# A change to a kernel

A Trainium2 kernel in raw Bass. Each change is traced through the code before it is run; then its result is given, and at the end why.

## The inputs

From the reference program:

~~~python
kernel_name = 'mk_adj_resnorm_d2_adj_r2_be4c98'
~~~

The reference program's inputs, by name, type and shape:

~~~text
x: float32 [64, 128, 512]
adj: float32 [128, 128]
L0_gnn_bias: float32 [128]
L1_gnn_W_lang: float32 [512, 512]
L1_gnn_W_grav: float32 [512, 512]
L1_gnn_W_V: float32 [512, 512]
L1_gnn_W_O: float32 [512, 512]
L1_gnn_gate_logit: float32 []
L1_gnn_log_sigma: float32 []
~~~

## The kernel

This version passes the check below. Parts that the changes do not touch are left out, as marked.

~~~python
import math
from contextlib import ExitStack
import concourse.bass as bass
from concourse import mybir
F32 = mybir.dt.float32
F16 = mybir.dt.float16
BF16 = mybir.dt.bfloat16
I32 = mybir.dt.int32
ALU = mybir.AluOpType
ACT = mybir.ActivationFunctionType
AX = mybir.AxisListType
P = 128
EXPONENT = 0x7F800000
def wait(eng, sem, value):
    if not isinstance(value, int) or value > 0:
        eng.wait_ge(sem, value)
def build(nc, x, adj, bias, wlT, wgT, wv, woT, gate, log_sigma, out):
    B, L, NODES = x.shape
    assert L == P and NODES % P == 0
    KB = NODES // P
    GB = 4
    NG = B // GB
    K_NEAR = max(int(NODES * 0.3), 1)
    ROUNDS = 1
    FIRST_GUESS, COUNTS, TARGET = 0.525, 3, K_NEAR - 4.0
    STEP = 1.0 / (0.3476 * (NODES - 1))
    CB = 4
    NC = B // CB
    LG = P // CB
    CL = L // LG
# ... lines 31 to 33 left out
    X_HAT = 2.0 ** 12
    S_SCALE = 1.0 / (X_HAT * X_HAT * B)
    X_UP, W_UP, A_UP, H_UP, K_UP = 2.0 ** 13, 2.0 ** 14, 2.0 ** 12, 1.0, 2.0 ** 14
    XW_DOWN, U_DOWN, VO_DOWN, V_DOWN = 2.0 ** -17, 2.0 ** -8, 2.0 ** -22, 2.0 ** -8
    M_DOWN, HALF_DOWN = 2.0 ** -16, 2.0 ** -6
# ... lines 39 to 41 left out
    TAKEN, SELF, PAD, ABOVE = -1e30, -2e30, -3e30, 1e20
# ... lines 43 to 46 left out
    with ExitStack() as ctx:
# ... lines 48 to 50 left out
            return ctx.enter_context(nc.semaphore(name))
        bank01 = [ctx.enter_context(nc.psum_tensor(f"bank{i}", [P, 512], F32)) for i in range(2)]
# ... lines 53 to 59 stand in the diff
        ident_up = sb("ident_up", [P, P], F16)
        rn_dram = nc.dram_tensor("rn_dram", [P, GB], F32, kind="Internal").ap()
# ... lines 62 to 83 left out
        up = sb("up", [P, 8])
# ... lines 85 to 88 left out
        top8 = sb("top8", [P, 2, 8])
# ... lines 90 to 96 left out
        extra_f = sb("extra_f", [1, 2])
        extra_i = sb("extra_i", [1, 4], I32)
# ... lines 99 to 105 left out
        cf = sb("cf", [P, 8, GB])
        KIB = 1024
        arena = sb("arena", [P, 198 * KIB // 4])
        def at(start, free, dt=F32):
            size = (2 if dt == F16 else 4)
            n = 1
            for d in free:
                n *= d
            flat = arena[:, start // 4:(start + n * size) // 4]
            if dt == F16:
                flat = flat.bitcast(F16)
            if len(free) == 1:
                return flat
            names = "abcd"[:len(free)]
            spec = f"p ({' '.join(names)}) -> p {' '.join(names)}"
            return flat.rearrange(spec, **dict(zip(names, free)))
# ... lines 122 to 126 left out
        S = at(176 * KIB, [KB, NODES])
        work = at(184 * KIB, [KB, NODES + 8])
# ... lines 129 to 141 left out
        first_x = at(128 * KIB, [GB, NODES])
        first_x_h = at(136 * KIB, [GB, NODES], F16)
        first_x_l = at(140 * KIB, [GB, NODES], F16)
# ... lines 145 to 147 left out
        A = work[:, :, 0:NODES]
        squares = at(176 * KIB, [KB, NODES])
        squares2 = at(144 * KIB, [KB, NODES])
        vo_h = [at(k * KIB, [KB, NODES], F16) for k in (144, 152)]
        vo_l = [at(k * KIB, [KB, NODES], F16) for k in (148, 156)]
# ... lines 153 to 155 left out
        cross = rinv_rep
        tally = at(193 * KIB - KIB // 2, [2, NODES])
        xg = [at(0, [GB, NODES]), at(176 * KIB, [GB, NODES])]
        x_h = at(8 * KIB, [GB, NODES], F16)
        x_l = at(12 * KIB, [GB, NODES], F16)
        xw_h = at(16 * KIB, [GB, KB, P], F16)
        xw_l = at(20 * KIB, [GB, KB, P], F16)
        y = at(24 * KIB, [GB, NODES])
        h = [at(32 * KIB, [GB, NODES]), at(40 * KIB, [GB, NODES])]
        hT = [at(k * KIB, [2 * KB, GB, P], F16) for k in (160, 48)]
# ... lines 166 to 170 left out
        HALF = GB // 2
# ... lines 172 to 178 left out
        diag_l, diag_g, dev, a_l, e_g, a_g, k_g, k_mix, rn_row = (
# ... lines 180 to 185 left out
        names = """consts_made picks_made const_steps small_in
            first_half sq_ready half_summed ssum_ready nrm_ps nrm_in nrm_ready rinv_made rinv_ready spread_ps xn_ready xn_h_ready xn_l_ready gram_ps cross_out gram_full
            S_ready S_turned work_ready work_23_ready pick_steps need_ready most_ready var_ready deviation_ready more_steps0 more_steps1 rank_made A_ready
            w_in0 w_in1 w_in2 w_in3 magn_ready magn_x magn_all_ready magn_root scale_steps scale_ready
            adj_parts x_biased w_scaled wn_ps wn_h_ready wn_rest wn_out m_ps u_out vo_out vo_magn_ready vo_turned vo_root vo_steps w_h_ready w_l_ready vo_ps
            deg_ps deg_steps deg_in deg_root dinv_ready dinv_ps d_ready an_h_ready an_l_ready an_f
            col_exp col_steps
            x_in0 x_in1 x_h_ready x_l_ready xw_ps xw_h_ready xw_l_ready mix_ps mixed y_ready stats_ready
            ln1_var ln1_log ln1_exp ln1_steps ln1_ready h_ready hh_ready hl_ready hT_in hT_ps hT_h_ready hT_l_ready
            zl_ps zl_h_ready zl_l_ready zg_ps zg_h_ready zg_l_ready
            gl_ps gg_ps half_l_ps half_g_ps half_l_h_ready half_g_h_ready half_l_l_ready half_g_l_ready nl_in nl_log nl_exp nl_steps r_ready dg_ready
            dev_ready rn_out rn_in hk_ready e_ready graph_steps cf_steps cf_ready k_ready kg_ready cl_ready
            v_ps v_h_ready v_l_ready kT_ps kT_h_ready kT_l_ready kT_in out_ps y2_ready
# ... lines 199 to 201 left out
        def three(pe, dst, ah, al, bh, bl, start, stop):
            pe.matmul(dst, ah, bh, start=start, stop=False)
            pe.matmul(dst, ah, bl, start=False, stop=False)
            return pe.matmul(dst, al, bh, start=False, stop=stop)
        def per_item(c):
            return c.unsqueeze(2).broadcast_to([P, GB, P])
# ... lines 208 to 212 left out
        def _(sp):
            for half in range(2):
                mine = slice(half * CL // 2, (half + 1) * CL // 2)
# ... lines 216 to 283 left out
        def _(pool):
# ... lines 285 to 318 left out
            def low(dst, raw, hi, pieces, done):
                n = dst.shape[1]
                for i in range(pieces):
                    mine = slice(i * n // pieces, (i + 1) * n // pieces)
                    last = pool.tensor_tensor(dst[:, mine, :], raw[:, mine, :], hi[:, mine, :], ALU.subtract)
# ... lines 324 to 330 left out
            pool.tensor_tensor(adj_l[:], adj_sb[:], adj_h[:], ALU.subtract).then_inc(s["adj_parts"], 1)
# ... lines 332 to 336 left out
            def upper_low(n, i):
                pool.wait_ge(s["w_h_ready"], 3 + n)
                pool.wait_ge(s["w_l_ready"], 2 + n)
                low(u_l[i], u_raw[i], u_h[i], BLOCKS // 2, s["w_l_ready"])
            def residual(g, slot, b):
                wait(pool, s["mixed"], g * GB - GB + (b + 1))
                pool.tensor_tensor(y[:, b, :], y[:, b, :], xg[slot][:, b, :], ALU.add).then_inc(s["y_ready"], 1)
            def low_h(g, slot, b):
                pool.wait_ge(s["hh_ready"], g * GB - GB + (b + 1))
                pool.tensor_tensor(h_l[:, b, :], h[slot][:, b, :], h_h[:, b, :], ALU.subtract).then_inc(s["hl_ready"], 1)
# ... lines 347 to 368 stand in the diff
            def keep_warm(n):
# ... lines 370 to 374 left out
            def item_sums(c, slot):
                pe.wait_ge(s["ssum_ready"], c + 1)
                wait(pe, s["nrm_in"], c)
                for k in range(KB):
                    mm = pe.matmul(bank[7][:, k * CB:(k + 1) * CB], ssum[slot][:, k * P:(k + 1) * P], item_of[:],
                                   start=True, stop=True)
                mm.then_inc(s["nrm_ps"], 1)
            def spread(c, slot):
                pe.wait_ge(s["rinv_ready"], c + 1)
                wait(pe, s["xn_ready"], c * CL - CL)
                for k in range(KB):
                    mm = pe.transpose(bank[5 + slot][:, k * P:(k + 1) * P],
                                      rinv_rep[:, k, :], ident[:])
                mm.then_inc(s["spread_ps"], 1)
            def cross_product(r, xh, xl, start, stop):
                mine = slice(r * P, (r + 1) * P)
                pe.matmul(cross_ps[r], xh[:, mine], xl[:, mine], start=start, stop=stop, skip_group_check=True)
            def gram(c, rows, first=False, last=False, ts=range(CL)):
                for t in ts:
                    for r in rows:
                        o = bass.ds(c * CL + t, 1) if not isinstance(c, int) else slice(c * CL + t, c * CL + t + 1)
                        xh = xn_h[:, o, :].rearrange("p a n -> p (a n)")
                        xl = xn_l[:, o, :].rearrange("p a n -> p (a n)")
                        begin = first and t == 0
                        end = last and t == CL - 1
                        mine, right = slice(r * P, (r + 1) * P), slice((r + 1) * P, NODES)
                        if not begin or r == 0:
                            cross_product(r, xh, xl, start=(begin and r == 0), stop=(end and r == 0))
                        mm = pe.matmul(bank[r][:, 0:NODES - r * P], xh[:, mine], xh[:, r * P:], start=begin,
                                       stop=(end and r == KB - 1))
                        if begin and r:
                            cross_product(r, xh, xl, start=False, stop=False)
                        if r < KB - 1:
                            pe.matmul(bank[r][:, P:NODES - r * P], xh[:, mine], xl[:, right], start=False, stop=False)
                            mm = pe.matmul(bank[r][:, P:NODES - r * P], xl[:, mine], xh[:, right], start=False,
                                           stop=end)
                        if end:
                            mm.then_inc(s["gram_ps"], 1)
            def finish_diagonal(r):
                pe.wait_ge(s["cross_out"], r + 1)
                pe.matmul(bank[r][:, 0:P], ident[:], cross[:, r, :], start=False, stop=False, skip_group_check=True)
                pe.matmul(bank[r][:, 0:P], cross[:, r, :], ident[:], start=False, stop=True,
                          skip_group_check=True).then_inc(s["gram_full"], 1)
            def turn(dst, i, j):
                return pe.transpose(dst, S[:, i, j * P:(j + 1) * P], ident[:])
# ... lines 420 to 448 left out
            for c in range(NC - 2, NC):
                if c + 1 < NC:
# ... lines 451 to 458 stand in the diff
            turn(bank[5][:, P:2 * P], 1, 2).then_inc(s["S_turned"], 1)
            turn(bank[6][:, 0:P], 0, 3)
            turn(bank[6][:, P:2 * P], 1, 3).then_inc(s["S_turned"], 1)
            def needs_along(pair):
                pe.wait_ge(s["need_ready"], pair + 1)
# ... lines 464 to 480 stand in the diff
                dst = bank[b] if to is None else to
                for k in range(KB):
                    mm = three(pe, dst[:, k * P:(k + 1) * P],
# ... lines 484 to 506 stand in the diff
                pe.wait_ge(s["scale_ready"], 4)
                wait(pe, s["wn_out"], n - 1)
                for k in range(KB):
# ... lines 510 to 515 stand in the diff
                          skip_group_check=True).then_inc(s["wn_rest"], 1)
            u_bank = [[bank[4 + d] for d in range(KB)], [bank[d] for d in range(KB)]]
# ... lines 518 to 524 stand in the diff
                    mm = three(pe, u_bank[i][d][:, 0:NODES - d * P],
                               wn_h[i][:, j, d * P:(d + 1) * P], wn_l[i][:, j, d * P:(d + 1) * P],
                               wn_h[i][:, j, d * P:], wn_l[i][:, j, d * P:], start=(j == 0), stop=(j == KB - 1))
                mm.then_inc(s["m_ps"], 1)
            def project_group(g):
                pe.wait_ge(s["x_l_ready"], g + 1)
                for b in range(GB):
                    wait(pe, s["zg_l_ready"], g * GB - GB + (b + 1))
                    project_x(g, b, x_h, x_l)
# ... lines 534 to 538 left out
            def mix_nodes(g, b, ks=range(KB)):
# ... lines 540 to 544 left out
                for k in ks:
                    if isinstance(g, int) and g == 0 and b == 0:
                        pe.wait_ge(s["an_l_ready"], k + 1)
                    mm = three(pe, bank[b][:], xw_h[:, b, k, :], xw_l[:, b, k, :],
# ... lines 549 to 551 left out
            def first_turn(b):
                pe.wait_ge(s["h_ready"], b + 1)
                for k in range(KB):
                    mm = pe.transpose(bank[b][:, k * P:(k + 1) * P], h[0][:, b, k * P:(k + 1) * P], ident[:])
                mm.then_inc(s["hT_ps"], 1)
            def project_z(g, slot, i, freed, done):
                for n, e in enumerate(E_ORDER):
                    wait(pe, freed[0], freed[1] + (n + 1))
                    for k in range(e + 1):
                        block = UPPER[k] + e - k
                        mm = three(pe, bank[n][:], u_h[i][:, block, :], u_l[i][:, block, :],
                                   hT_h[slot][:, k, :, :], hT_l[slot][:, k, :, :], start=(k == 0), stop=(k == e))
                    mm.then_inc(done, 1)
            def half_products(i, slot, done):
                for b in range(GB):
                    for e in range(KB):
                        mm = three(pe, bank[4 + i][:, b * P:(b + 1) * P], z_h[i][:, e, b, :], z_l[i][:, e, b, :],
# ... lines 569 to 593 left out
            def body(g, slot, has_next, has_second):
# ... lines 595 to 637 left out
                else:
                    pe.wait_ge(s["k_ready"], g + 1)
                    for b in range(GB):
                        mm = pe.transpose(bank[6][:, b * P:(b + 1) * P], k_mix[:, b, :], ident[:])
# ... lines 642 to 645 left out
            def degrees(rows):
                for i in rows:
                    pe.wait_ge(s["A_ready"], i + 1)
                    for k in range(KB):
                        mm = pe.matmul(bank[7][:, k:k + 1], A[:, i, k * P:(k + 1) * P], ones[:, 0:1],
                                       start=(i == 0 and k == 0), stop=(i == KB - 1 and k == KB - 1),
# ... lines 652 to 677 stand in the diff
            turn_weight(0, 0)
            turn_weight(0, 1)
            pe.wait_ge(s["dinv_ready"], 1)
            for k in range(KB):
                mm = pe.transpose(bank[6][:, k * P:(k + 1) * P], dinv_rep[:, k, :], ident[:])
            mm.then_inc(s["dinv_ps"], 1)
            less_high(0, 0)
            less_high(0, 1)
            turn_weight(0, 2)
# ... lines 687 to 715 left out
        def _(act):
# ... lines 717 to 766 left out
            def s_out(dst, src):
                act.activation(dst, src, ACT.Copy, scale=S_SCALE).then_inc(s["S_ready"], 1)
            def cross_out(r):
                act.wait_ge(s["gram_ps"], r + 1)
                act.wait_ge(s["spread_ps"], NC)
                act.activation(cross[:, r, :], cross_ps[r], ACT.Copy).then_inc(s["cross_out"], 1)
            act.wait_ge(s["consts_made"], 4)
            act.wait_ge(s["xn_l_ready"], (NC - SLOTS + 1) * CL)
            for n, i in enumerate((1, 0, 3)):
                act.wait_ge(s[f"w_in{i}"], 16)
                wait(act, s["magn_ready"], n)
                act.activation(squares, w_raw[i], ACT.Square, accum_out=magn[:, i:i + 1]).then_inc(s["magn_ready"], 1)
            cross_out(0)
            cross_out(1)
            act.wait_ge(s["magn_ready"], 3)
            act.wait_ge(s["xn_l_ready"], NC * CL)
            act.wait_ge(s["gram_full"], 2)
            s_out(S[:, 0, :], bank[0][:])
            s_out(S[:, 1, P:], bank[1][:, 0:NODES - P])
# ... lines 786 to 795 stand in the diff
            act.activation(squares2[:, 0, 0:P], adj_sb[:], ACT.Square,
                           accum_out=magn[:, 4:5]).then_inc(s["magn_ready"], 1)
            deviation(0)
# ... lines 799 to 801 left out
            act.activation(magn_diag[:], ident[0:8, 0:8], ACT.Copy, scale=magn_top[:]).then_inc(s["magn_root"], 1)
            def weight_high(i):
                raw = w_raw[2 + i]
                act.activation(raw, raw, ACT.Copy, scale=up[:, 2 + i:3 + i]).then_inc(s["w_scaled"], 1)
                act.wait_ge(s["w_scaled"], i + 1)
                act.activation(vo_h[i], raw, ACT.Copy).then_inc(s["w_h_ready"], 1)
            act.wait_ge(s["scale_ready"], 2)
            weight_high(0)
            weight_high(1)
# ... lines 811 to 829 stand in the diff
                               scale=XW_DOWN).then_inc(s["w_scaled"], 1)
                act.wait_ge(s["w_scaled"], 4 + b)
                act.activation(xw_h[:, b, :, :], first_xw[:, b, :, :], ACT.Copy).then_inc(s["xw_h_ready"], 1)
            def x_high(g, slot, loads, items):
                act.wait_ge(s[f"x_in{slot}"], loads * 16)
                wait(act, s["xw_ps"], g * GB)
                for b in items:
                    act.activation(x_h[:, b, :], xg[slot][:, b, :], ACT.Copy,
                                   scale=up[:, 5:6]).then_inc(s["x_h_ready"], 1)
            def xw_high(g, first):
                for b in range(GB):
                    act.wait_ge(s["xw_ps"], g * GB + (b + 1))
                    act.activation(xw_h[:, b, :, :], bank[first + b][:], ACT.Copy, scale=XW_DOWN).then_inc(s["xw_h_ready"], 1)
            def add_bias(g, b):
                act.wait_ge(s["mix_ps"], g * GB + (b + 1))
                if isinstance(g, int) and g < 2:
                    wait(act, s["h_ready"], g * (b + 1))
                else:
                    act.wait_ge(s["hh_ready"], g * GB - 2 * GB + (b + 1))
                act.activation(y[:, b, :], bank[b][:], ACT.Identity, scale=c1(ALPHA_C),
                               bias=bias_c[:]).then_inc(s["mixed"], 1)
# ... lines 851 to 861 left out
            def upper_out(i, d):
                n = (1 - i) * KB
                act.wait_ge(s["m_ps"], n + d + 1)
                src = bank[d] if i else bank[4 + d]
                act.activation(u_raw[i][:, UPPER[d], :], src[:, 0:P], ACT.Copy,
                               scale=0.5 * M_DOWN).then_inc(s["u_out"], 1)
                if d < KB - 1:
                    act.activation(u_raw[i][:, UPPER[d] + 1:UPPER[d] + KB - d, :], src[:, P:NODES - d * P],
                                   ACT.Copy, scale=M_DOWN).then_inc(s["u_out"], 1)
            def upper_high(i):
                act.wait_ge(s["u_out"], (2 - i) * (2 * KB - 1))
                act.activation(u_h[i], u_raw[i], ACT.Copy).then_inc(s["w_h_ready"], 1)
            def vo_out(d):
                act.wait_ge(s["vo_ps"], d + 1)
                act.activation(vo_raw[:, d, :], bank[d][:], ACT.Copy, scale=VO_DOWN).then_inc(s["vo_out"], 1)
# ... lines 877 to 899 stand in the diff
            act.wait_ge(s["x_in0"], 16)
            act.wait_ge(s["small_in"], 64)
            x_biased(slice(0, HALF))
            for d in range(KB):
                upper_out(1, d)
            x_biased(slice(HALF, GB))
# ... lines 906 to 922 left out
            def first_roots(g, n):
                act.wait_ge(s["ln1_var"], g * 2 + (n + 1))
                mine = slice(n * HALF, (n + 1) * HALF)
# ... lines 926 to 937 left out
            def body(g, slot, has_next, has_second, has_previous, loads=0):
                def z_high(i, ps, done, n):
                    act.wait_ge(ps, g * GB + (n + 1))
                    act.activation(z_h[i][:, E_ORDER[n], :, :], bank[n][:].rearrange("p (b n) -> p b n", b=GB),
                                   ACT.Copy, scale=U_DOWN).then_inc(done, 1)
                def half_high(i, src, ready, done):
                    act.wait_ge(ready, g + 1)
                    act.activation(half_h[i], src, ACT.Copy, scale=HALF_DOWN).then_inc(done, 1)
# ... lines 946 to 951 stand in the diff
                    xw_high(g + 1, 0)
                if isinstance(g, int) and g == 0:
                    act.wait_ge(s["w_scaled"], 4 + KB)
# ... lines 955 to 966 stand in the diff
                half_high(0, bank[4][:].rearrange("p (b n) -> p b n", b=GB), s["half_l_ps"], s["half_l_h_ready"])
                log_exp(g, nl, s["nl_in"], s["nl_log"], s["nl_exp"])
                if has_next:
# ... lines 970 to 972 left out
                wait(act, s["graph_steps"], g * 4)
                for b in range(GB):
                    ex = act.activation(e_g[:, b, :], bank[5][:, b * P:(b + 1) * P], ACT.Exp,
                                        scale=c1(KAPPA), bias=cf[:, 0, b:b + 1])
                ex.then_inc(s["e_ready"], 1)
                if has_next:
                    add_bias(g + 1, 1)
                    add_bias(g + 1, 2)
# ... lines 981 to 986 stand in the diff
                    first_roots(g + 1, 1)
                v_high(0)
# ... lines 989 to 997 stand in the diff
                    xw_high(g + 2, 4)
                if not has_next:
                    act.wait_ge(s["kT_ps"], 1)
                    act.activation(kT_h, bank[6][:].rearrange("p (b n) -> p b n", b=GB), ACT.Copy,
                                   scale=K_UP).then_inc(s["kT_h_ready"], 1)
            def hT_high(b):
                act.wait_ge(s["hT_ps"], b + 1)
                act.activation(hT_h[0][:, :, b, :], bank[b][:].rearrange("p (k n) -> p k n", k=KB),
                               ACT.Copy).then_inc(s["hT_h_ready"], 1)
# ... lines 1007 to 1040 left out
        def _(dve):
# ... lines 1042 to 1082 left out
            for c in range(1, NC):
# ... lines 1084 to 1087 left out
                if c + 1 < NC:
                    squared_norms(c + 1)
            dve.wait_ge(s["nrm_in"], NC)
            dve.tensor_reduce(magn[:, 5:6], chunk_max[:], AX.X, ALU.max).then_inc(s["magn_x"], 1)
            dve.wait_ge(s["xn_l_ready"], NC * CL)
            dve.memset(work[:, :, NODES:], PAD).then_inc(s["work_ready"], 1)
            def fill_work(r, done):
                dve.wait_ge(s["S_ready"], done)
                dve.tensor_copy(work[:, r, 0:NODES], S[:, r, :]).then_inc(s["work_ready"], 1)
# ... lines 1097 to 1109 stand in the diff
                    dve.scalar_tensor_tensor(xw_l[:, b, :, :], bank[first + b][:].rearrange("p (k n) -> p k n", k=KB),
                                             XW_DOWN, xw_h[:, b, :, :], ALU.mult,
                                             ALU.subtract).then_inc(s["xw_l_ready"], 1)
            MEAN, D, VAR, DEV, HIGH, NEED, LEFT, COUNT, PACE, T = range(10)
            C, U = T + COUNTS, T + 2 * COUNTS
            def pick(pair, n, between=lambda step: None):
                r0 = 2 * pair
# ... lines 1117 to 1193 left out
                dve.tensor_scalar(g(LEFT), g(NEED), -8.0 * ROUNDS, None, ALU.add).then_inc(ps, 1)
                n += 1
                for i in range(ROUNDS):
                    dve.wait_ge(ps, n)
                    for t in range(2):
                        dve.max(top8[:, t, :], w[t]).then_inc(ps, 1)
                    n += 2
                    dve.wait_ge(ps, n)
# ... lines 1202 to 1225 stand in the diff
                    dve.wait_ge(ms, i * 6 + 8)
                    for t in range(2):
                        dve.tensor_scalar(cut8[:, t, :], rank[:, 0:8], g(LEFT)[:, t:t + 1], PAD, ALU.is_ge, ALU.mult)
                    dve.memset(work[:, r0:r0 + 2, NODES:], PAD).then_inc(ms, 8)
                    dve.wait_ge(ms, i * 6 + 16)
                    dve.tensor_scalar(g(LEFT), g(LEFT), -8.0, None, ALU.add).then_inc(ms, 8)
                    dve.max(top8[:, 0, :], w[0])
                    dve.max(top8[:, 1, :], w[1]).then_inc(ms, 8)
# ... lines 1234 to 1251 left out
            def scales(step):
# ... lines 1253 to 1265 left out
                dve.tensor_scalar(up[:, 0:5], ipw[:, 0:5], W_UP, None, ALU.mult).then_inc(s["scale_ready"], 1)
                dve.tensor_scalar(up[:, 5:6], ipw[:, 5:6], X_UP, None, ALU.mult).then_inc(s["scale_ready"], 1)
                dve.wait_ge(s["scale_ready"], 1)
                for i in range(2):
                    dve.tensor_scalar(ident_w[i], ident[:], up[:, i:i + 1], None, ALU.mult).then_inc(s["scale_ready"], 1)
# ... lines 1271 to 1286 stand in the diff
            dve.wait_ge(s["deg_ps"], 1)
            dve.tensor_scalar(deg_m[:], bank[7][:, 0:KB], 1e-34, None, ALU.max).then_inc(s["deg_in"], 1)
# ... lines 1289 to 1332 left out
            dve.tensor_tensor(u_l[1], u_raw[1], u_h[1], ALU.subtract).then_inc(s["w_l_ready"], 1)
# ... lines 1334 to 1389 left out
            def body(g, slot, has_next, has_second, has_previous):
# ... lines 1391 to 1406 left out
                if has_previous:
                    second_stats(g - 1, 2)
                z_low(1, s["zg_h_ready"], s["zg_l_ready"], 1)
                if has_previous:
                    second_stats(g - 1, 3)
                z_low(1, s["zg_h_ready"], s["zg_l_ready"], 2)
                z_low(1, s["zg_h_ready"], s["zg_l_ready"], 3)
                if has_previous:
# ... lines 1415 to 1422 stand in the diff
                    second_norm(0)
                    second_norm(1)
                z_low(0, s["zl_h_ready"], s["zl_l_ready"], 1)
                if has_previous:
# ... lines 1427 to 1433 left out
                dve.tensor_reduce(cf[:, 1, :], diag_g, AX.X, ALU.add).then_inc(s["dg_ready"], 1)
# ... lines 1435 to 1442 stand in the diff
                dve.tensor_tensor(diag_l, gl, for_items(ident[:]), ALU.mult).then_inc(s["nl_steps"], 1)
                half_low(0, gl, s["half_l_l_ready"])
                dve.wait_ge(s["nl_steps"], g * 2 + 1)
# ... lines 1446 to 1453 stand in the diff
                def v_low(b):
                    dve.wait_ge(s["v_h_ready"], g * GB + (b + 1))
                    dve.scalar_tensor_tensor(v_l[:, b, :], bank[b][:], V_DOWN, v_h[:, b, :], ALU.mult,
                                             ALU.subtract).then_inc(s["v_l_ready"], 1)
                dve.wait_ge(s["gl_ps"], g + 1)
                dve.scalar_tensor_tensor(gl, gl, 0.0, for_items(mask[:]), ALU.max, ALU.mult).then_inc(gs, 1)
                if has_next:
# ... lines 1461 to 1465 left out
                dve.tensor_reduce(cf[:, 6, :], a_g, AX.X, ALU.add).then_inc(gs, 1)
                dve.wait_ge(gs, g * 4 + 3)
                dve.tensor_scalar(cf[:, 6, :], cf[:, 6, :], ROW_EPS, None, ALU.max).then_inc(fs, 1)
                dve.wait_ge(fs, g * 6 + 1)
                dve.reciprocal(cf[:, 6, :], cf[:, 6, :]).then_inc(fs, 1)
                dve.wait_ge(fs, g * 6 + 2)
                dve.tensor_scalar(cf[:, 7, :], cf[:, 6, :], c1(W_G), None, ALU.mult).then_inc(s["cf_ready"], 1)
# ... lines 1473 to 1480 stand in the diff
                dve.tensor_tensor(a_l, gl, rn_row.rearrange("p b n -> p (b n)").rearrange("p (n b) -> p b n", b=GB),
                                  ALU.mult).then_inc(gs, 1)
                dve.wait_ge(gs, g * 4 + 4)
                dve.tensor_reduce(cf[:, 2, :], a_l, AX.X, ALU.add).then_inc(fs, 1)
                if has_next:
                    first_stats(g + 1, 2)
                dve.wait_ge(fs, g * 6 + 3)
                dve.tensor_tensor(cf[:, 4, :], cf[:, 2, :], nl[:, 5, :], ALU.mult).then_inc(fs, 1)
# ... lines 1489 to 1500 left out
                for b in range(GB):
                    last = dve.scalar_tensor_tensor(k_mix[:, b, :], a_l[:, b, :], cf[:, 3, b:b + 1], k_g[:, b, :],
# ... lines 1503 to 1573 left out
            dve.tensor_scalar(vo_scale[:, 1:2].bitcast(I32), vo_scale[:, 0:1].bitcast(I32), EXPONENT, None,
                              ALU.bitwise_and).then_inc(vs, 1)
            dve.wait_ge(vs, 6)
            dve.reciprocal(vo_scale[:, 2:3], vo_scale[:, 1:2]).then_inc(vs, 1)
            dve.tensor_tensor(c1(BETA_C), c1(BETA_C), vo_scale[:, 1:2], ALU.mult).then_inc(cs, 1)
# ... lines 1579 to 1585 stand in the diff
                    body(j * 2 + t, t % 2, True, True, True)
            body(NG - 3, (NG - 3) % 2, True, True, True)
            body(NG - 2, (NG - 2) % 2, True, False, True)
            body(NG - 1, (NG - 1) % 2, False, False, True)
            for b in range(GB):
                second_stats(NG - 1, b)
            second_moments(NG - 1)
            second_factors(NG - 1)
# ... lines 1594 to 1618 left out
~~~

## The check

Each version is built for the chip and then run in the instruction-level simulator with its race detector on. The run must end, and the outputs must be finite and agree with the reference within bounds. A version can fail by a data race, a semaphore race, a deadlock, NaN or inf, wrong values, a read of memory that it has not written, or a refusal by the build. The simulator fills memory that was never written with NaN and refuses most reads of bytes that still belong to an earlier tile. The race detector takes semaphore waits and drains, with what follows from them, as order. Queue order serves between TensorE's matmuls and transposes, except in the row-tile case below; on another engine it does not order a compute instruction's write after an earlier compute instruction's read, whatever the distance. It also counts as data races, when nothing orders them, two engines on one PSUM bank and 32-partition quadrant, reads included; two matmuls from different row tiles of one tiling mode into one bank and quadrant; and two Pool instructions in which different Q7 cores both read or both write the same 16 partitions, the cores being counted from each operand's start partition. A wait on an engine's compute instruction covers its earlier compute instructions. Most reads of SBUF or PSUM bytes last written under another tensor's name are refused, padding included.

## Change 1, to the kernel above

~~~diff
--- before.py
+++ after.py
@@ -53,7 +53,7 @@
         pair23 = ctx.enter_context(nc.psum_tensor("pair23", [P, 2, 512], F32))
         bank = bank01 + [pair23[:, i, :] for i in range(2)]
         bank += [ctx.enter_context(nc.psum_tensor(f"bank{i}", [P, 512], F32)) for i in range(4, 8)]
-        first_bank = [bank[1], bank[2], bank[3], bank[6]]
+        first_bank = bank[0:GB]
         cross_ps = [bank[4][:, 0:P], bank[1][:, 3 * P:4 * P], bank[2][:, 2 * P:3 * P], bank[3][:, P:2 * P]]
         ident = sb("ident", [P, P])
         ones = sb("ones", [P, P])
@@ -347,22 +347,29 @@
             upper_low(1, 0)
             pool.wait_ge(s["w_h_ready"], 5)
             low(blocks(w3_l), blocks(vo_raw), blocks(w3_h), 8, s["w_l_ready"])
-            def body(g, slot, has_next):
-                if has_next:
-                    for b in range(GB - 1):
+            def x_low(g, slot, items):
+                for b in items:
+                    pool.wait_ge(s["x_h_ready"], g * GB + (b + 1))
+                    low = pool.scalar_tensor_tensor(x_l[:, b, :], xg[slot][:, b, :], up[:, 5:6], x_h[:, b, :], ALU.mult,
+                                                   ALU.subtract)
+                if items[-1] == GB - 1:
+                    low.then_inc(s["x_l_ready"], 1)
+            def body(g, slot, has_next, has_second):
+                if has_second:
+                    x_low(g + 2, slot, range(GB))
+                if has_next:
+                    for b in range(GB):
                         residual(g + 1, 1 - slot, b)
-                pool.wait_ge(s["cf_ready"], g + 1)
-                wait(pool, s["kT_in"], g * 16)
-                pool.tensor_tensor(k_g, a_g, per_item(cf[:, 7, :]), ALU.mult).then_inc(s["kg_ready"], 1)
-                if has_next:
-                    residual(g + 1, 1 - slot, 3)
                     for b in range(GB):
                         low_h(g + 1, 1 - slot, b)
-            body(0, 0, True)
-            with pool.Fori(0, NG // 2 - 1) as j:
+            x_low(1, 1, range(GB))
+            body(0, 0, True, True)
+            with pool.Fori(0, NG // 2 - 2) as j:
                 for t in (1, 2):
-                    body(j * 2 + t, t % 2, True)
-            body(NG - 1, (NG - 1) % 2, False)
+                    body(j * 2 + t, t % 2, True, True)
+            body(NG - 3, (NG - 3) % 2, True, True)
+            body(NG - 2, (NG - 2) % 2, True, False)
+            body(NG - 1, (NG - 1) % 2, False, False)
         @block.tensor
         def _(pe):
             pe.wait_ge(s["consts_made"], 1)
@@ -451,8 +458,10 @@
                     spread(c + 1, (c + 1) % 2)
                 for t in range(CL):
                     rows_01(c, c % 2, t, last=(c == NC - 1))
+            gram(0, range(2, KB), first=True)
             finish_diagonal(0)
             finish_diagonal(1)
+            gram(1, range(2, KB))
             pe.wait_ge(s["S_ready"], 2)
             turn(bank[7][:, 0:P], 0, 1).then_inc(s["S_turned"], 1)
             turn(bank[5][:, 0:P], 0, 2)
@@ -464,17 +473,17 @@
                 for t in range(2):
                     mm = pe.transpose(bank[6][0:1, t * P:(t + 1) * P], guess[:, 5, t:t + 1], ident[:])
                 mm.then_inc(s["most_ready"], 1)
-            for c in range(NC):
-                gram(c, range(2, KB), first=(c == 0), last=(c == NC - 1))
-                if c == 2:
+            for c in range(2, NC):
+                gram(c, range(2, KB), last=(c == NC - 1))
+                if c == 4:
                     pe.wait_ge(s["magn_ready"], 5)
                     pe.wait_ge(s["magn_x"], 1)
                     pe.transpose(bank[4][0:8, 0:P], magn[:], ident[:]).then_inc(s["magn_all_ready"], 1)
-                if c == 4:
+                if c == 6:
                     pe.wait_ge(s["magn_root"], 2)
                     pe.matmul(bank[4][:, 0:8], ones[0:8, :], magn_diag[:], start=True,
                               stop=True).then_inc(s["magn_all_ready"], 1)
-                if c == 9:
+                if c == 12:
                     pe.wait_ge(s["S_ready"], 5)
                     needs_along(0)
             def project_x(g, b, xh, xl, to=None):
@@ -484,23 +493,6 @@
                                xh[:, b, k * P:(k + 1) * P], xl[:, b, k * P:(k + 1) * P],
                                adj_h[:], adj_l[:], start=True, stop=True)
                 mm.then_inc(s["xw_ps"], 1)
-            finish_diagonal(2)
-            finish_diagonal(3)
-            pe.wait_ge(s["S_ready"], 6)
-            turn(bank[7][:, P:2 * P], 2, 3).then_inc(s["S_turned"], 1)
-            def first_project(b):
-                pe.wait_ge(s["adj_parts"], 3)
-                pe.wait_ge(s["x_l_ready"], 1)
-                pe.wait_ge(s["S_ready"], 7)
-                project_x(0, b, first_x_h, first_x_l, first_bank[b])
-            OUT_OF_ROW = [2, 4, 6, 7]
-            def vo_product(d):
-                pe.wait_ge(s["w_l_ready"], 2)
-                wait(pe, s["xw_h_ready"], d)
-                for f in range(KB):
-                    mm = three(pe, bank[d][:], vo_h[0][:, f, d * P:(d + 1) * P], vo_l[0][:, f, d * P:(d + 1) * P],
-                               vo_h[1][:, f, :], vo_l[1][:, f, :], start=(f == 0), stop=(f == KB - 1))
-                mm.then_inc(s["vo_ps"], 1)
             def turn_weight(i, j):
                 n = (1 - i) * KB + j
                 pe.wait_ge(s[f"w_in{i}"], 16)
@@ -510,6 +502,26 @@
                     mm = pe.matmul(bank[4 + j % 2][:, k * P:(k + 1) * P], w_raw[i][:, k, j * P:(j + 1) * P],
                                    ident_w[i], start=(k == 0), stop=(k == KB - 1), skip_group_check=True)
                 mm.then_inc(s["wn_ps"], 1)
+            turn_weight(1, 0)
+            finish_diagonal(2)
+            finish_diagonal(3)
+            turn_weight(1, 1)
+            pe.wait_ge(s["S_ready"], 6)
+            turn(bank[7][:, P:2 * P], 2, 3).then_inc(s["S_turned"], 1)
+            def first_project(b):
+                pe.wait_ge(s["adj_parts"], 3)
+                pe.wait_ge(s["x_l_ready"], 1)
+                pe.wait_ge(s["vo_out"], b + 1)
+                project_x(0, b, first_x_h, first_x_l, first_bank[b])
+            OUT_OF_ROW = [2, 4, 6, 7]
+            def vo_product(d):
+                pe.wait_ge(s["w_l_ready"], 2)
+                if d == 2:
+                    pe.wait_ge(s["S_ready"], 8)
+                for f in range(KB):
+                    mm = three(pe, bank[d][:], vo_h[0][:, f, d * P:(d + 1) * P], vo_l[0][:, f, d * P:(d + 1) * P],
+                               vo_h[1][:, f, :], vo_l[1][:, f, :], start=(f == 0), stop=(f == KB - 1))
+                mm.then_inc(s["vo_ps"], 1)
             def less_high(i, j):
                 pe.wait_ge(s["wn_h_ready"], (1 - i) * KB + j + 1)
                 pe.matmul(bank[4 + j % 2][:], ident_neg, wn_h[i][:, j, :], start=False, stop=True,
@@ -518,7 +530,7 @@
             def upper_product(i, d):
                 pe.wait_ge(s["wn_out"], (2 - i) * KB)
                 if i:
-                    pe.wait_ge(s["vo_out"], d + 1)
+                    pe.wait_ge(s["xw_h_ready"], d + 1)
                 elif d == KB - 1:
                     pe.wait_ge(s["vo_steps"], 4)
                 for j in range(KB):
@@ -652,26 +664,20 @@
                                        skip_group_check=True)
                 if rows[-1] == KB - 1:
                     mm.then_inc(s["deg_ps"], 1)
-            turn_weight(1, 0)
-            turn_weight(1, 1)
             vo_product(0)
             less_high(1, 0)
             less_high(1, 1)
-            first_project(0)
-            first_project(1)
+            vo_product(1)
             turn_weight(1, 2)
             turn_weight(1, 3)
-            pe.wait_ge(s["S_ready"], 8)
+            vo_product(2)
             degrees(range(0, 2))
-            first_project(2)
-            first_project(3)
-            vo_product(1)
             less_high(1, 2)
             less_high(1, 3)
-            vo_product(2)
-            pe.wait_ge(s["xw_h_ready"], KB)
+            vo_product(3)
             needs_along(1)
-            vo_product(3)
+            for b in range(GB):
+                first_project(b)
             for d in range(KB):
                 upper_product(1, d)
             degrees(range(2, KB))
@@ -786,10 +792,14 @@
             def deviation(pair):
                 act.wait_ge(s["var_ready"], pair + 1)
                 act.activation(guess[:, 3, :], guess[:, 3, :], ACT.Sqrt).then_inc(s["deviation_ready"], 1)
+            def fill_out(dst, src, scale=1.0):
+                act.activation(dst, src, ACT.Copy, scale=scale).then_inc(s["work_23_ready"], 1)
             act.wait_ge(s["S_turned"], 3)
             for dst, src in ((S[:, 1, 0:P], bank[7][:, 0:P]), (S[:, 2, 0:2 * P], bank[5][:, 0:2 * P]),
                              (S[:, 3, 0:2 * P], bank[6][:, 0:2 * P])):
                 act.activation(dst, src, ACT.Copy).then_inc(s["S_ready"], 1)
+            fill_out(work[:, 2, 0:2 * P], bank[5][:, 0:2 * P])
+            fill_out(work[:, 3, 0:2 * P], bank[6][:, 0:2 * P])
             act.wait_ge(s["w_in2"], 16)
             act.activation(squares2, w_raw[2], ACT.Square, accum_out=magn[:, 2:3]).then_inc(s["magn_ready"], 1)
             act.wait_ge(s["magn_ready"], 4)
@@ -811,19 +821,6 @@
             act.activation(adj_sb[:], adj_sb[:], ACT.Copy, scale=up[:, 4:5]).then_inc(s["adj_parts"], 1)
             act.wait_ge(s["adj_parts"], 1)
             act.activation(adj_h[:], adj_sb[:], ACT.Copy).then_inc(s["adj_parts"], 1)
-            act.wait_ge(s["w_in2"], 32)
-            act.activation(first_x, first_x, ACT.Copy, scale=up[:, 5:6]).then_inc(s["w_scaled"], 1)
-            cross_out(2)
-            cross_out(3)
-            act.wait_ge(s["w_scaled"], 3)
-            act.wait_ge(s["w_l_ready"], 2)
-            act.activation(first_x_h, first_x, ACT.Copy).then_inc(s["x_h_ready"], GB)
-            act.wait_ge(s["gram_full"], 3)
-            s_out(S[:, 2, 2 * P:], bank[2][:, 0:2 * P])
-            act.wait_ge(s["gram_full"], 4)
-            s_out(S[:, 3, 3 * P:], bank[3][:, 0:P])
-            act.wait_ge(s["S_turned"], 4)
-            act.activation(S[:, 3, 2 * P:3 * P], bank[7][:, P:2 * P], ACT.Copy).then_inc(s["S_ready"], 1)
             def first_xw_high(b):
                 act.wait_ge(s["xw_ps"], b + 1)
                 act.activation(first_xw[:, b, :, :], first_bank[b][:].rearrange("p (k n) -> p k n", k=KB), ACT.Copy,
@@ -877,23 +874,36 @@
                 act.wait_ge(s["vo_out"], d + 1)
                 act.activation(vo_squares[:, d, :], vo_raw[:, d, :], ACT.Square,
                                accum_out=vo_magn[:, d:d + 1]).then_inc(s["vo_magn_ready"], 1)
+            cross_out(2)
+            cross_out(3)
             turned_high(1, 0)
+            act.wait_ge(s["gram_full"], 3)
+            s_out(S[:, 2, 2 * P:], bank[2][:, 0:2 * P])
+            act.wait_ge(s["gram_full"], 4)
+            s_out(S[:, 3, 3 * P:], bank[3][:, 0:P])
+            fill_out(work[:, 2, 3 * P:NODES], bank[2][:, P:2 * P], S_SCALE)
+            act.wait_ge(s["S_turned"], 4)
+            fill_out(work[:, 3, 2 * P:3 * P], bank[7][:, P:2 * P])
+            act.activation(S[:, 3, 2 * P:3 * P], bank[7][:, P:2 * P], ACT.Copy).then_inc(s["S_ready"], 1)
             turned_high(1, 1)
-            deviation(1)
+            act.wait_ge(s["w_in2"], 32)
+            act.activation(first_x, first_x, ACT.Copy, scale=up[:, 5:6]).then_inc(s["w_scaled"], 1)
+            act.wait_ge(s["w_scaled"], 3)
+            act.wait_ge(s["w_l_ready"], 2)
+            act.activation(first_x_h, first_x, ACT.Copy).then_inc(s["x_h_ready"], GB)
             turned_low(1, 0)
             turned_low(1, 1)
-            first_xw_high(0)
-            first_xw_high(1)
+            vo_out(0)
+            deviation(1)
             turned_high(1, 2)
             turned_high(1, 3)
-            first_xw_high(2)
-            first_xw_high(3)
-            vo_out(0)
+            vo_out(1)
+            vo_out(2)
             turned_low(1, 2)
             turned_low(1, 3)
-            vo_out(1)
-            vo_out(2)
             vo_out(3)
+            for b in range(GB):
+                first_xw_high(b)
             def x_biased(items):
                 act.activation(xg[0][:, items, :], xg[0][:, items, :], ACT.Identity,
                                bias=bias_c[:]).then_inc(s["x_biased"], 1)
@@ -946,6 +956,14 @@
                 def v_high(b):
                     act.wait_ge(s["v_ps"], g * GB + (b + 1))
                     act.activation(v_h[:, b, :], bank[b][:], ACT.Copy, scale=V_DOWN).then_inc(s["v_h_ready"], 1)
+                def k_gravity():
+                    act.wait_ge(s["cf_ready"], g + 1)
+                    wait(act, s["kT_in"], g * 16)
+                    for b in range(GB):
+                        last = act.activation(k_g[:, b, :], a_g[:, b, :], ACT.Copy, scale=cf[:, 7, b:b + 1])
+                    last.then_inc(s["kg_ready"], 1)
+                if has_second and has_previous:
+                    x_high(g + 2, slot, loads, range(GB))
                 for n in range(KB):
                     z_high(1, s["zg_ps"], s["zg_h_ready"], n)
                 if not has_previous:
@@ -955,12 +973,8 @@
                     act.activation(w3_h, vo_raw, ACT.Copy).then_inc(s["w_h_ready"], 1)
                 if has_previous:
                     log_exp(g - 1, ln2, s["ln2_var"], s["ln2_log"], s["ln2_exp"])
-                if has_second and has_previous:
-                    x_high(g + 2, slot, loads, range(0, HALF))
                 for n in range(KB):
                     z_high(0, s["zl_ps"], s["zl_h_ready"], n)
-                    if has_second and has_previous and n < HALF:
-                        x_high(g + 2, slot, loads, range(HALF + n, HALF + n + 1))
                 if has_second and not has_previous:
                     x_high(g + 2, slot, loads, range(GB))
                 half_high(1, dev, s["dev_ready"], s["half_g_h_ready"])
@@ -981,6 +995,8 @@
                 if has_next:
                     first_roots(g + 1, 0)
                     add_bias(g + 1, 3)
+                k_gravity()
+                if has_next:
                     first_norm(g + 1, 1 - slot, 0)
                     first_norm(g + 1, 1 - slot, 1)
                 if has_next:
@@ -989,9 +1005,10 @@
                 if has_next:
                     act.wait_ge(s["k_ready"], g + 1)
                     act.activation(k_parts[:, 0:GB, :], k_mix, ACT.Copy, scale=K_UP).then_inc(s["kT_h_ready"], 1)
+                v_high(1)
+                if has_next:
                     first_norm(g + 1, 1 - slot, 2)
                     first_norm(g + 1, 1 - slot, 3)
-                v_high(1)
                 v_high(2)
                 v_high(3)
                 if has_second:
@@ -1097,13 +1114,6 @@
                 dve.wait_ge(s["work_ready"], 1 + 2 * r + 1)
                 dve.tensor_tensor(work[:, r, r * P:(r + 1) * P], work[:, r, r * P:(r + 1) * P], self_mark[:],
                                   ALU.add).then_inc(s["work_ready"], 1)
-            def x_low(g, slot, items):
-                for b in items:
-                    dve.wait_ge(s["x_h_ready"], g * GB + (b + 1))
-                    low = dve.scalar_tensor_tensor(x_l[:, b, :], xg[slot][:, b, :], up[:, 5:6], x_h[:, b, :], ALU.mult,
-                                                   ALU.subtract)
-                if items[-1] == GB - 1:
-                    low.then_inc(s["x_l_ready"], 1)
             def xw_low(g, first):
                 for b in range(GB):
                     dve.wait_ge(s["xw_h_ready"], g * GB + (b + 1))
@@ -1202,24 +1212,27 @@
                     dve.tensor_tensor(top8[:], top8[:], cut[:, :, 8 * i:8 * (i + 1)], ALU.add).then_inc(ps, 1)
                     dve.memset(work[:, r0:r0 + 2, NODES:], PAD).then_inc(ps, 1)
                     n += 2
-                    dve.wait_ge(ps, n)
-                    for t in range(2):
-                        dve.match_replace(w[t], top8[:, t, :], w[t], TAKEN).then_inc(ps, 1)
-                    n += 2
+                    if i < ROUNDS - 1:
+                        dve.wait_ge(ps, n)
+                        for t in range(2):
+                            dve.match_replace(w[t], top8[:, t, :], w[t], TAKEN).then_inc(ps, 1)
+                        n += 2
+                needs = bank[6][0:1, 0:2 * P]
+                found, loaded = (extra_i[0:1, 2 * pair + i:2 * pair + i + 1] for i in range(2))
                 dve.wait_ge(s["most_ready"], pair + 1)
-                needs = bank[6][0:1, 0:2 * P]
                 dve.tensor_reduce(extra_f[0:1, pair:pair + 1], needs, AX.X, ALU.max).then_inc(ps, 1)
                 n += 1
                 dve.wait_ge(ps, n)
-                dve.tensor_scalar(extra_i[0:1, 2 * pair:2 * pair + 1], extra_f[0:1, pair:pair + 1], 7.0 - 8 * ROUNDS, 8.0, ALU.add,
+                dve.tensor_scalar(found, extra_f[0:1, pair:pair + 1], 7.0 - 8 * ROUNDS, 8.0, ALU.add,
                                   ALU.max).then_inc(ps, 1)
-                n += 1
+                dve.match_replace(w[0], top8[:, 0, :], w[0], TAKEN).then_inc(ps, 1)
+                dve.wait_ge(ps, n + 1)
+                dve.tensor_scalar(loaded, found, 0xF8, None, ALU.bitwise_and).then_inc(ps, 1)
+                dve.match_replace(w[1], top8[:, 1, :], w[1], TAKEN).then_inc(ps, 1)
+                n += 4
+                dve.wait_ge(ps, n - 1)
+                extra = dve.value_load(loaded, min_val=8, max_val=K_NEAR)
                 dve.wait_ge(ps, n)
-                dve.tensor_scalar(extra_i[0:1, 2 * pair + 1:2 * pair + 2], extra_i[0:1, 2 * pair:2 * pair + 1], 0xF8, None,
-                                  ALU.bitwise_and).then_inc(ps, 1)
-                n += 1
-                dve.wait_ge(ps, n)
-                extra = dve.value_load(extra_i[0:1, 2 * pair + 1:2 * pair + 2], min_val=8, max_val=K_NEAR)
                 ms = s[f"more_steps{pair}"]
                 dve.memset(cut8[:], 0.0).then_inc(ms, 8)
                 with dve.Fori(0, extra, 8) as i:
@@ -1271,16 +1284,11 @@
             picked = pick(0, 0, scales)
             keep(0, picked)
             filled = s["work_23_ready"]
-            dve.wait_ge(s["S_ready"], 5)
             for r in range(2, KB):
-                dve.tensor_copy(work[:, r, 0:2 * P], S[:, r, 0:2 * P]).then_inc(filled, 1)
-            dve.wait_ge(s["S_ready"], 6)
-            dve.tensor_tensor(work[:, 2, 2 * P:3 * P], S[:, 2, 2 * P:3 * P], self_mark[:], ALU.add).then_inc(filled, 1)
-            dve.tensor_copy(work[:, 2, 3 * P:NODES], S[:, 2, 3 * P:]).then_inc(filled, 1)
-            dve.wait_ge(s["S_ready"], 7)
-            dve.tensor_tensor(work[:, 3, 3 * P:NODES], S[:, 3, 3 * P:], self_mark[:], ALU.add).then_inc(filled, 1)
+                mine = slice(r * P, (r + 1) * P)
+                dve.wait_ge(s["S_ready"], 4 + r)
+                dve.tensor_tensor(work[:, r, mine], S[:, r, mine], self_mark[:], ALU.add).then_inc(filled, 1)
             dve.wait_ge(s["S_ready"], 8)
-            dve.tensor_copy(work[:, 3, 2 * P:3 * P], S[:, 3, 2 * P:3 * P]).then_inc(filled, 1)
             picked = pick(1, picked)
             keep(1, picked)
             ds_ = s["deg_steps"]
@@ -1415,8 +1423,6 @@
                     second_moments(g - 1)
                 if not has_previous:
                     xw_low(g + 1, 0)
-                if has_second and has_previous:
-                    x_low(g + 2, slot, range(0, 1))
                 z_low(0, s["zl_h_ready"], s["zl_l_ready"], 0)
                 if has_previous:
                     second_factors(g - 1)
@@ -1435,8 +1441,6 @@
                 dve.wait_ge(s["dg_ready"], g * 2 + 2)
                 dve.tensor_tensor(dev, gg, per_item(cf[:, 1, :]), ALU.subtract).then_inc(s["dev_ready"], 1)
                 dve.tensor_scalar(cf[:, 0, :], cf[:, 1, :], c1(HK), None, ALU.mult).then_inc(s["hk_ready"], 1)
-                if has_second:
-                    x_low(g + 2, slot, range(1 if has_previous else 0, 2))
                 dve.wait_ge(s["half_g_h_ready"], g + 1)
                 half_low(1, dev, s["half_g_l_ready"])
                 dve.wait_ge(s["half_l_h_ready"], g + 1)
@@ -1446,8 +1450,6 @@
                 dve.tensor_reduce(nl[:, 5, :], diag_l, AX.X, ALU.add).then_inc(s["nl_steps"], 1)
                 dve.wait_ge(s["nl_steps"], g * 2 + 2)
                 dve.tensor_scalar(nl[:, 0, :], nl[:, 5, :], 2.0, 1e-18, ALU.mult, ALU.max).then_inc(s["nl_in"], 1)
-                if has_second:
-                    x_low(g + 2, slot, range(HALF, HALF + 1))
                 newton(g, nl, s["nl_exp"], s["nl_steps2"], nl[:, 3, :], 3).then_inc(s["nl_steps2"], 1)
                 dve.wait_ge(s["nl_steps2"], g * 3 + 3)
                 dve.tensor_scalar(nl[:, 5, :], nl[:, 3, :], c1(CAP_C), None, ALU.min).then_inc(s["r_ready"], 1)
@@ -1473,8 +1475,6 @@
                 if has_next:
                     first_stats(g + 1, 1)
                     first_moments(g + 1, 0)
-                if has_second:
-                    x_low(g + 2, slot, range(HALF + 1, GB))
                 if has_next:
                     first_factors(g + 1, 0)
                 dve.wait_ge(s["rn_in"], g * 16 + 16)
@@ -1579,7 +1579,6 @@
             dve.wait_ge(vs, 7)
             dve.tensor_scalar(vo_scale[:, 3:4], vo_scale[:, 2:3], W_UP, None, ALU.mult).then_inc(vs, 1)
             dve.wait_ge(cs, 10)
-            x_low(1, 1, range(GB))
             body(0, 0, True, True, False)
             with dve.Fori(0, NG // 2 - 2) as j:
                 for t in (1, 2):
~~~

### Trace

**Step 1. Inventory, in diff order.**
- `first_bank` becomes banks 0 to 3 (was 1, 2, 3, 6).
- Pool gains `x_low`, called as `x_low(1, 1, ...)` before the bodies and as `x_low(g + 2, ...)` inside them. It loses the `k_g` product, and its loop is peeled.
- PE: `gram` chunks 0 and 1 of rows 2, 3 (banks 2, 3) move around `finish_diagonal`. The magnitude work moves to c == 4 and 6, and `needs_along(0)` to c == 12.
- PE: `turn_weight(1, 0)` and `(1, 1)` (banks 4, 5) go ahead of the last diagonals. `first_project` now waits on `vo_out`, `vo_product(2)` on `S_ready` 8, and `upper_product(1, d)` on `xw_h_ready`.
- PE: the product order becomes all `vo_product`, then all `first_project`.
- ACT: `fill_out` writes rows 2, 3 of `work` from banks 5, 6, 2, 7 and increments `work_23_ready`. The setup block is reordered to match.
- ACT body: `k_gravity` is added, `x_high(g + 2)` moves to the body's start, and `v_high(1)` moves earlier.
- DVE: all `x_low` calls go, the copies into `work` go, and in `pick` the last `match_replace` is interleaved with the `found`/`loaded` steps.

**Step 2. Early use of banks 5 and 6.** `S_ready` 5 arrives before `fill_out(work[:, 3, 0:2 * P], bank[6]...)`, and `needs_along(0)` writes bank 6. Can PE write under the ACT read? At c == 4 PE runs `pe.wait_ge(s["magn_ready"], 5)`. The fifth increment is the Square of `adj_sb`, issued on ACT after both fills. A wait on it covers them, so bank 6 at c == 12 and bank 5 in `turn_weight(1, 1)` are ordered.

**Step 3. Banks 2 and 7 late.** `fill_out(work[:, 2, 3 * P:NODES], bank[2]...)` and the bank 7 fill both precede the last copy that increments `S_ready`. The count is 2 + 3 + 2 + 1 = 8. `vo_product(2)` waits for 8 before touching bank 2, and `vo_product(3)` and `degrees` (bank 7) follow it on the PE queue. That wait settles the three banks.

**Step 4. `first_project` in banks 0 to 3.** It overwrites `vo_product(b)`'s bank after `pe.wait_ge(s["vo_out"], b + 1)`, which is the ACT read of that bank. `upper_product(1, d)` then waits for `xw_h_ready` d + 1. `first_xw_high(d)` reads the bank in the activation that increments `w_scaled`, ahead of the one that increments `xw_h_ready`. Ordered.

**Step 5. `work_23_ready` total.** Before: 2 + 1 + 1 + 1 + 1 = 6 on DVE. After: two early fills and two late ones on ACT make 4, and two self marks on DVE make 6. The wait inside `pick` is left out, but the total is unchanged.

**Step 6. `pick` interleaving.** From value n, `found` brings n + 1 and `match_replace` on `w[0]` n + 2. The wait for n + 1 covers `found`. `loaded` is n + 3 and the second replace n + 4. `dve.wait_ge(ps, n - 1)` after `n += 4` is the old n + 3, so `loaded` is complete, and the next wait covers the second replace. The counts agree.

**Step 7. `x_l` reuse in the steady bodies.** Does Pool's `x_low(g + 2)` overwrite `x_l` while PE still reads it? Pool waits for `x_h_ready` (g + 2) * 4 + b + 1. ACT's `x_high` for that group first runs `wait(act, s["xw_ps"], g * GB)` with g + 2 in place of g, so project groups up to g + 1 are done. For g = 1 that is `xw_ps` 12. The chain orders the write.

**Step 8. Pool's place for `x_low(1, 1)`.** On Pool the printed order is:
- `pool.wait_ge(s["w_h_ready"], 5)`
- `low(blocks(w3_l), blocks(vo_raw), blocks(w3_h), 8, ...)`
- the new `x_low(1, 1, range(GB))`

Formerly DVE ran `x_low(1, 1, range(GB))` just before its `body(0, ...)`, with no such wait shown beside it. Who supplies the fifth `w_h_ready`? `weight_high(0)` and `(1)` give 2. `upper_high`, once for each i, gives 4, which fits `upper_low`'s wait of 3 + n. The fifth is `act.activation(w3_h, vo_raw, ACT.Copy).then_inc(s["w_h_ready"], 1)`. Since `low` reads `w3_h`, the wait has to mean that instruction.

**Step 9. Where ACT issues `w3_h`.** It stands in ACT's `body(0)`, with `has_previous` false:
- four `z_high(1, ...)`
- `if not has_previous: xw_high(g + 1, 0)`
- the `w_scaled` wait
- `w3_h`

With g = 0, `xw_high(1, 0)` runs `act.wait_ge(s["xw_ps"], 1 * GB + (b + 1))`, so its first value is 5.

**Step 10. Who raises `xw_ps` to 5.** Only `project_x` increments it. The four `first_project` calls give 4. The fifth comes from `project_group(1)`, which begins with `pe.wait_ge(s["x_l_ready"], g + 1)`, value 2. `first_project` waits for 1, the setup part for `first_x_l`. The second increment is at b = 3 of `x_low(1, 1)`, now on Pool only.

Could the setup part, partly left out, give more than 1? `low` is used on `w_l_ready` with counts of one per call (`upper_low` waits for 2 + n), so 1 is the consistent reading.

**Step 11. The cycle.** Pool holds at `w_h_ready` >= 5 (value 4). ACT holds at `xw_ps` >= 5 (value 4), ahead of `w3_h`. PE holds in `project_group(1)` at `x_l_ready` >= 2 (value 1), whichever left-out line calls it. Each waits for the next in its own program order. In the earlier version DVE raised `x_l_ready` to 2 independently of Pool's `w3_l` work. No printed line breaks the ring, and it does not depend on timing.

**Step 12. Remaining places.** `k_gravity` waits for `cf_ready` and for `kT_in`, the same two waits the Pool product had, and increments `kg_ready` once per group. `x_low` on Pool has only SBUF operands, so the ban on PSUM for GpSimd is not met. The Trainium skill does not say whether `scalar_tensor_tensor` is offered on that engine, which leaves a small chance of a refusal.

**Step 13. Weighing.** The bank moves and counts traced above close. The three-engine ring of steps 8 to 11 is certain on every schedule and comes in the first group, before any output is complete. The forecast is a hang with Pool, ACT and PE waiting on each other.

Verdict before the run: it deadlocks (chance of passing: 4 in 100).

### Result

The version was refused by the build.

~~~text
ValueError: I-650: Engine Pool is invalid for TensorScalarPtr instruction. Must be DVE. A scalar_tensor_tensor runs only on the Vector engine (DVE), and the compiler refuses the program. Use nc.vector.scalar_tensor_tensor
  line 1615, in kernel: build(nc, *args, res)
  line 283, in build: @block.gpsimd
  line 365, in _: x_low(1, 1, range(GB))
  line 353, in x_low: low = pool.scalar_tensor_tensor(x_l[:, b, :], xg[slot][:, b, :], up[:, 5:6], x_h[:, b, :], ALU.mult,
~~~

## Trying a fix

I-650 says that scalar_tensor_tensor, built as TensorScalarPtr, runs only on DVE. Line 353 is the product inside the new Pool `x_low`; line 365 is `x_low(1, 1, range(GB))`, the first call reached. The same helper serves every `x_low(g + 2, slot, range(GB))`, so moving the helper to Pool set the fault off. Step 12 left this only a small chance. The ring of steps 8 to 11 has the same origin: Pool waits for `w_h_ready` 5 before that call, while ACT's `w3_h` stands behind `xw_ps` 5, which needs `x_l_ready` 2. A repair needs a legal engine and a setup call outside that ring. Separate Pool instructions would need an fp32 scratch and would leave the ring, so DVE, with its earlier call places, cures both.

~~~diff
--- before.py
+++ after.py
@@ -348,14 +348,5 @@
             pool.wait_ge(s["w_h_ready"], 5)
             low(blocks(w3_l), blocks(vo_raw), blocks(w3_h), 8, s["w_l_ready"])
-            def x_low(g, slot, items):
-                for b in items:
-                    pool.wait_ge(s["x_h_ready"], g * GB + (b + 1))
-                    low = pool.scalar_tensor_tensor(x_l[:, b, :], xg[slot][:, b, :], up[:, 5:6], x_h[:, b, :], ALU.mult,
-                                                   ALU.subtract)
-                if items[-1] == GB - 1:
-                    low.then_inc(s["x_l_ready"], 1)
             def body(g, slot, has_next, has_second):
-                if has_second:
-                    x_low(g + 2, slot, range(GB))
                 if has_next:
                     for b in range(GB):
@@ -363,5 +354,4 @@
                     for b in range(GB):
                         low_h(g + 1, 1 - slot, b)
-            x_low(1, 1, range(GB))
             body(0, 0, True, True)
             with pool.Fori(0, NG // 2 - 2) as j:
@@ -1115,4 +1105,11 @@
                 dve.tensor_tensor(work[:, r, r * P:(r + 1) * P], work[:, r, r * P:(r + 1) * P], self_mark[:],
                                   ALU.add).then_inc(s["work_ready"], 1)
+            def x_low(g, slot, items):
+                for b in items:
+                    dve.wait_ge(s["x_h_ready"], g * GB + (b + 1))
+                    low = dve.scalar_tensor_tensor(x_l[:, b, :], xg[slot][:, b, :], up[:, 5:6], x_h[:, b, :], ALU.mult,
+                                                   ALU.subtract)
+                if items[-1] == GB - 1:
+                    low.then_inc(s["x_l_ready"], 1)
             def xw_low(g, first):
                 for b in range(GB):
@@ -1424,4 +1421,6 @@
                 if not has_previous:
                     xw_low(g + 1, 0)
+                if has_second and has_previous:
+                    x_low(g + 2, slot, range(0, 1))
                 z_low(0, s["zl_h_ready"], s["zl_l_ready"], 0)
                 if has_previous:
@@ -1442,4 +1441,6 @@
                 dve.tensor_tensor(dev, gg, per_item(cf[:, 1, :]), ALU.subtract).then_inc(s["dev_ready"], 1)
                 dve.tensor_scalar(cf[:, 0, :], cf[:, 1, :], c1(HK), None, ALU.mult).then_inc(s["hk_ready"], 1)
+                if has_second:
+                    x_low(g + 2, slot, range(1 if has_previous else 0, 2))
                 dve.wait_ge(s["half_g_h_ready"], g + 1)
                 half_low(1, dev, s["half_g_l_ready"])
@@ -1451,4 +1452,6 @@
                 dve.wait_ge(s["nl_steps"], g * 2 + 2)
                 dve.tensor_scalar(nl[:, 0, :], nl[:, 5, :], 2.0, 1e-18, ALU.mult, ALU.max).then_inc(s["nl_in"], 1)
+                if has_second:
+                    x_low(g + 2, slot, range(HALF, HALF + 1))
                 newton(g, nl, s["nl_exp"], s["nl_steps2"], nl[:, 3, :], 3).then_inc(s["nl_steps2"], 1)
                 dve.wait_ge(s["nl_steps2"], g * 3 + 3)
@@ -1476,4 +1479,6 @@
                     first_stats(g + 1, 1)
                     first_moments(g + 1, 0)
+                if has_second:
+                    x_low(g + 2, slot, range(HALF + 1, GB))
                 if has_next:
                     first_factors(g + 1, 0)
@@ -1580,4 +1585,5 @@
             dve.tensor_scalar(vo_scale[:, 3:4], vo_scale[:, 2:3], W_UP, None, ALU.mult).then_inc(vs, 1)
             dve.wait_ge(cs, 10)
+            x_low(1, 1, range(GB))
             body(0, 0, True, True, False)
             with dve.Fori(0, NG // 2 - 2) as j:
~~~

The refused instruction leaves Pool, and DVE raises `x_l_ready` once per group, as in the passing version, without waiting for `w3_l`. The early `x_high` on ACT finds `xw_ps` already served by the previous body and only makes the DVE waits easier. The risk lies in what the refusal hid: the early fills of `work`, the reordered setup, the `x_in` wait at the body's start and the moved gravity product may meet left-out lines. A pass is somewhat more likely than not. Chance of passing: 66 in 100.

The patched version passed the check.

The pass confirms that `x_low` is accepted on DVE and that the patched version ends with sound outputs; it was not run on a chip. The patch cures the fault and gives up the move of `x_low` to Pool. The rest of change 1 stays. Pool's `has_second` is left unused in its `body`. The ring of steps 8 to 11 never ran, so its cure rests on the code, and the five DVE call places, four in `body` and one before it, were not tested singly. That `xw_ps` is already served when the early `x_high` starts follows from ACT's printed lines, since `xw_high(g + 2, 4)` in the previous body waits up to the same count.

## Why change 1 failed

The opcode of an instruction has to be one that its engine accepts, and the builder settles that while it traces the block, before any semaphore or buffer counts. The rule comes from the message. Before the change the same operands were legal because the call was `dve.scalar_tensor_tensor`; Pool's printed arithmetic was `tensor_tensor`. No chip meets the fault, since the refusal leaves no program.

On a chip. The build refuses this version, so no program exists and nothing reaches a chip.

The trace in hindsight. Step 12 met the deciding place and passed over it: it left only "a small chance of a refusal", and "small" had no basis. The printed code gave a warning: `scalar_tensor_tensor` appears only under `dve` in the earlier kernel, while Pool's printed arithmetic is `tensor_tensor`. Step 13 then ranked by schedule alone, although a build refusal comes before any hang, so its forecast of a hang was wrong. Step 1 also misplaces one call: only `turn_weight(1, 0)` goes ahead of the last diagonals, while `turn_weight(1, 1)` stands after `finish_diagonal(3)`. That slip did not decide the result.

The ring of steps 8 to 11 follows from the printed waits, with the left-out setup increment of `x_l_ready` read as 1. It was not run. The patched version does not have it, since DVE again issues `x_low(1, 1, range(GB))` ahead of its bodies, without Pool's wait for `w_h_ready` 5. The recounts of `S_ready` (8), `work_23_ready` (6) and `xw_ps` (12) hold.

To carry over. When a change moves an instruction to another engine, settle first whether that engine accepts the opcode: here `scalar_tensor_tensor` is accepted only on DVE, while Pool takes a plain `tensor_tensor`. A build refusal comes ahead of any deadlock in the ranking.
